# A change to a kernel

A Trainium2 kernel in raw Bass. Each change is traced through the code before it is run; then its result is given, and at the end why.

## The inputs

From the reference program:

~~~python
kernel_name = 'mk_perceiver_d1_seqx_r8_75bda9'
~~~

The reference program's inputs, by name, type and shape:

~~~text
x: float32 [16, 64, 128]
ctx_1024: float32 [16, 1601, 128]
L0_xattn_ln1_g: float32 [128]
L0_xattn_ln1_b: float32 [128]
L0_xattn_ln2_g: float32 [128]
L0_xattn_ln2_b: float32 [128]
L0_xattn_Wq: float32 [128, 1024]
L0_xattn_Wkv: float32 [128, 2048]
L0_xattn_Wo: float32 [1024, 128]
L0_attn_Wq: float32 [256, 128]
L0_attn_Wk: float32 [256, 128]
L0_attn_Wv: float32 [256, 128]
L0_attn_Wo: float32 [128, 256]
L0_attn_lq1: float32 [16, 8]
L0_attn_lk1: float32 [16, 8]
L0_attn_lq2: float32 [16, 8]
L0_attn_lk2: float32 [16, 8]
L0_attn_rms_scale: float32 [16]
L0_ffn_gate_w: float32 [8, 128]
L0_ffn_gate_b: float32 [8]
L0_ffn_expert_w: float32 [8, 128, 128]
L0_ffn_expert_b: float32 [8, 128]
~~~

## The kernel

This version passes the check below. Parts that the changes do not touch are left out, as marked.

~~~python
import concourse.bass as bass
from concourse import mybir
from contextlib import ExitStack
F32 = mybir.dt.float32
F16 = mybir.dt.float16
BF16 = mybir.dt.bfloat16
ALU = mybir.AluOpType
ACT = mybir.ActivationFunctionType
AX = mybir.AxisListType
B, NQ, D = 16, 64, 128
NCTX = 1601
H, DH = 16, 64
COLS = H * NQ
FULL = NCTX // 128
REST = NCTX - FULL * 128
TILES = FULL + 1
UNITS = TILES + 1
LAT = TILES
HALF = COLS // 2
GROUPS = 4
# ... lines 21 to 28 left out
class Turn:
    def __init__(self, off):
        self.off = off
    def plus(self, d):
        return Turn(self.off + d)
    def times(self, per, add=0):
        return per * self.off + add
class Signal:
    def __init__(self, sem, per=1):
        self.sem, self.per = sem, per
# ... lines 39 to 59 stand in the diff
    for u, (early, late) in enumerate(PLAN):
        order += early + ([("ol", 0), ("ol", 1)] if u == LATENTS_AT else []) + late
# ... lines 62 to 72 stand in the diff
              lq1, lk1, lq2, lk2, rms_scale, gate_w, gate_b, expert_w, expert_b, out):
    es = ExitStack()
    with es:
        def sb(name, shape, dt=F32):
            return es.enter_context(nc.sbuf_tensor(name, shape, dt))
        def sem(name, per=1):
            return Signal(es.enter_context(nc.semaphore(name)), per)
        ident = sb("ident", [128, 128])
        ident16 = sb("ident16", [128, 128], F16)
        ones = sb("ones", [128, 128])
        ones16 = sb("ones16", [1, 64], F16)
        rcol = sb("rcol", [128, 8])
        rinv = sb("rinv", [128, 8])
        rb = sb("rb", [128, COLS])
# ... lines 87 to 97 left out
        q_hi = [part(2048 * p, 1024, F16) for p in range(2)]
        q_lo = [part(2048 * p + 1024, 1024, F16) for p in range(2)]
        p_hi = [part(4096 + 1024 * k, 512, F16) for k in range(NPB)]
        p_lo = [part(4608 + 1024 * k, 512, F16) for k in range(NPB)]
# ... lines 102 to 108 left out
        G_hi = sb("G_hi", [128, H, 256], F16)
        G_lo = sb("G_lo", [128, H, 256], F16)
        WO_hi = sb("WO_hi", [128, H, 256], F16)
        WO_lo = sb("WO_lo", [128, H, 256], F16)
# ... lines 113 to 115 left out
        lx = sb("lx", [NQ, B, D])
        lk_hi = sb("lk_hi", [NQ, B, D], F16)
        lk_lo = sb("lk_lo", [NQ, B, D], F16)
        lT = sb("lT", [128, B * NQ])
        lT_hi = sb("lT_hi", [128, B * NQ], F16)
        lT_lo = sb("lT_lo", [128, B * NQ], F16)
        cT_hi = [sb(f"cT_hi{p}", [128, NQ], F16) for p in range(2)]
        cT_lo = [sb(f"cT_lo{p}", [128, NQ], F16) for p in range(2)]
        ck_hi = [sb(f"ck_hi{p}", [NQ, D], F16) for p in range(2)]
        ck_lo = [sb(f"ck_lo{p}", [NQ, D], F16) for p in range(2)]
        raw = [sb(f"raw{p}", [128, TILES, D]) for p in range(2)]
        xk = [sb(f"xk{p}", [128, 2, TILES, D], F16) for p in range(2)]
        xk_hi, xk_lo = ([xk[p][:, k] for p in range(2)] for k in range(2))
        xT_hi = [sb(f"xT_hi{p}", [128, TILES * 128], F16) for p in range(2)]
        xT_lo = [sb(f"xT_lo{p}", [128, TILES * 128], F16) for p in range(2)]
        srow = sb("srow", [1, COLS])
        attnT = sb("attnT", [128, B * NQ])
        st = sb("st", [128, 16, 6])
        sm = sb("sm", [128, 8, 16])
        stc = sb("stc", [128, TILES, 6])
        smc = sb("smc", [128, 8, TILES])
# ... lines 137 to 142 stand in the diff
        wqk_sb = sb("wqk_sb", [128, 2, 2, 128])
        wqkT = sb("wqkT", [128, 2, 2, 128])
        pick16 = sb("pick16", [128, 16])
        pick = sb("pick", [128, 4])
        wv_sb = sb("wv_sb", [128, 2, 128])
        wvaT = sb("wvaT", [128, 256])
# ... lines 149 to 162 left out
        o_hi = lT[:].bitcast(F16).rearrange("p (c n) -> p c n", c=2)
        o_lo = ew[:].rearrange("p e o -> p (e o)").bitcast(F16).rearrange("p (c n) -> p c n", c=2)
        eb = sb("eb", [NE, 128])
        inv_dram = nc.dram_tensor("inv_dram", (2, COLS), F32, kind="Internal").ap()
        S = es.enter_context(nc.psum_tensor("S", [128, 4, 512], F32))
        OA = es.enter_context(nc.psum_tensor("OA", [128, 2, 512], F32))
        WW = es.enter_context(nc.psum_tensor("WW", [128, 2, 512], F32))
        W = [WW[:, k, :] for k in range(2)]
# ... lines 171 to 196 left out
        lat_hi = sem("lat_hi")
        lat_lo = sem("lat_lo")
        rstd_step = sem("rstd_step")
        s_done = sem("s_done", UNITS)
        e_done = sem("e_done", UNITS)
        lo_done = sem("lo_done", UNITS)
# ... lines 203 to 212 stand in the diff
        inv_row = sem("inv_row", 16)
        rb_in = sem("rb_in", 16)
        o_normed = sem("o_normed", 2)
        o_hi_done = sem("o_hi_done", 2)
        o_split = sem("o_split", 2)
        stats_ok = sem("stats_ok")
        normed = sem("normed")
        split_hi = sem("split_hi", GROUPS)
        split = sem("split", GROUPS)
# ... lines 222 to 225 left out
        dve_step = sem("dve_step", 4)
# ... lines 227 to 230 left out
        def load_raw(sp, turn):
            p = turn.off % 2
            b = turn.times(1)
            first, last = ctx_in[b:b + 1, 0:FULL * 128, :], ctx_in[b:b + 1, FULL * 128:NCTX, :]
            sp.dma_start(raw[p][:, 0:FULL, :],
                         first.rearrange("o (p t) d -> p (o t) d", t=FULL)).then_inc(ld_raw[p].sem, 16)
            sp.dma_start(raw[p][0:REST, FULL, :],
                         last.rearrange("o p d -> p (o d)")).then_inc(ld_raw[p].sem, 16)
        FOLDS = 3 * H // 2
        fold_banks = [W[0][:, 0:256], W[1][:, 0:256], OA[:, 0, 0:256], OA[:, 1, 0:256]]
# ... lines 241 to 256 left out
        def bn(turn, t):
            r = rows_of(t)
            return nc.vector.bn_stats(stc[0:r, t, :], raw[turn.off % 2][0:r, t, :])
        def token_group(t, turn, g):
            if g < 3:
                return t[turn.off % 2][:, 4 * g:4 * g + 4, 1:D]
            return t[turn.off % 2][0:REST, FULL:TILES, 1:D]
        def raw_loaded(turn):
# ... lines 265 to 270 stand in the diff
            sp.wait_ge(den_inv.sem, den_inv.upto(turn))
            row = inv_dram[turn.off % 2]
            sp.dma_start(row.rearrange("(p j) -> p j", j=8), rinv[:]).then_inc(inv_row.sem, 16)
            sp.wait_ge(inv_row.sem, landed(turn))
            sp.dma_start(rb[:], row.rearrange("(o n) -> o n", o=1).to_broadcast([128, COLS])).then_inc(rb_in.sem, 16)
        def denominators(eng, vec, turn):
            eng.wait_ge(oa_free.sem, oa_free.upto(turn))
            eng.wait_ge(free["ol"].sem, free["ol"].upto(turn, 1))
            vec.tensor_tensor(srow[:], o_sb[0:1, 0, :], o_sb[0:1, 1, :], ALU.add).then_inc(srow_done.sem, 1)
        def normalise_outputs(eng, vec, turn):
            for k in range(2):
                cols = slice(k * HALF, (k + 1) * HALF)
                eng.wait_ge(rb_in.sem, landed(turn))
# ... lines 284 to 286 left out
        def outputs_low(eng, vec, turn):
            for k in range(2):
                cols = slice(k * HALF, (k + 1) * HALF)
# ... lines 290 to 315 left out
        ex_mm, ex_prod, ex_b, ex_sum, ex_add, ex_odd, ex_out = (
            sem("ex_" + n) for n in ("mm", "prod", "xb", "sum", "add", "odd", "out"))
# ... lines 318 to 322 left out
        LAST = Turn(B - 1)
        LAST_OUT = {("pj", 0): OA[:, 0, :]}
        EARLY = TB - 1
        X1_AT, H_AT = 7, 12
        PJ_TILE, X1_TILE, H_TILE = 1, 2, 3
        def early_bank(k):
            return W[k][:, 0:128 * (4 if k == 0 else EARLY - 4)]
        def early_x1(pe):
            for k in range(2):
                for t in range(4 * k, min(4 * k + 4, EARLY)):
                    ins = nc.tensor.transpose(W[k][:, 128 * (t % 4):128 * (t % 4) + 128],
                                              attnT[:, 128 * t:128 * t + 128], ident[:])
            ins.then_inc(ta["x1t"].sem, 1)
        def early_variances(dve, link):
            wait(dve, "x1t", Turn(0))
            dve.wait_ge(ld_res.sem, 16)
            dve.wait_ge(split.sem, split.upto(LAST, GROUPS - 1))
# ... lines 340 to 344 left out
        def early_columns(pe):
            wait(pe, "h", Turn(0))
            for k in range(2):
                for t in range(4 * k, min(4 * k + 4, EARLY)):
                    ins = nc.tensor.transpose(W[k][:, 128 * (t % 4):128 * (t % 4) + 128], hn[:, t, :], ident[:])
            ins.then_inc(ta["ht"].sem, 1)
        def early_columns_out(act):
            wait(act, "ht", Turn(0))
            act.wait_ge(pv_done.sem, pv_done.upto(LAST.plus(-1), TILES - 1))
            for k in range(2):
                w = 128 * (4 if k == 0 else EARLY - 4)
                ins = nc.scalar.copy(hT[:, 512 * k:512 * k + w], early_bank(k))
            ins.then_inc(ta["hcopy"].sem, 1)
        def inverse_deviation(pool, n):
            pool.wait_ge(var_rdy.sem, n + 1)
            w = B if n < 2 else (EARLY if n == 2 else TB)
# ... lines 361 to 417 left out
        def small_weights_scalar(act, g):
# ... lines 419 to 423 left out
            if g == 0:
                ins = nc.scalar.copy(wqkT[:].rearrange("p k c n -> p (k c n)"), w)
            if g == 1:
                act.wait_ge(rms_rdy.sem, 1)
                nc.scalar.copy(wvaT[:], w[:, 0:256])
                ins = nc.scalar.activation(woaT[:].rearrange("p c n -> p (c n)"), w[:, 256:512], ACT.Copy,
                                           scale=rmsc[:])
            if g == 2:
                ins = nc.scalar.copy(gwT[:], w[:, 0:NE])
# ... lines 433 to 445 left out
        def side_out(item, turn):
            if turn is LAST and item in LAST_OUT:
                return LAST_OUT[item]
            return W[BANK[item]]
        def reciprocals(dve, turn):
            dve.wait_ge(den_col.sem, landed(turn))
# ... lines 452 to 454 left out
        def tail_vector(dve, link):
            def last_residual():
                wait(dve, "x1t", Turn(1))
                x_ = xres[:, EARLY, :]
                link(nc.vector.tensor_tensor(x_, OA[:, 1, 256:384], x_, ALU.add))
                variances(link, range(EARLY, TB))
            def keys(t, src):
# ... lines 462 to 464 left out
                k_ = src.rearrange("p (c n) -> p c n", c=2).unsqueeze(2).to_broadcast([128, 2, 4, 128])
                p_ = pick[:].unsqueeze(1).to_broadcast([128, 2, 4]).unsqueeze(3).to_broadcast([128, 2, 4, 128])
                nc.vector.tensor_tensor(Kx[t.off % 2][:], k_, p_, ALU.mult).then_inc(ta["kx"].sem, 1)
            def maxima(t, k):
                dve.wait_ge(ta["scores"].sem, ta["scores"].upto(t, k))
                src = S[:, 2 * k:2 * k + 2, :].rearrange("p g (k m) -> p (g k) m", m=64)
                nc.vector.tensor_reduce(amx[:, 16 * k:16 * k + 16], src, AX.X, ALU.max).then_inc(ta["max"].sem, 1)
# ... lines 472 to 474 left out
                nc.vector.tensor_tensor(E[t.off % 2][:, 2 * k:2 * k + 2].rearrange("p g c k (a m) -> p (g c k a) m", a=2),
                                        src, bc(amx[:, 16 * k:16 * k + 16], 64), ALU.subtract)\
# ... lines 477 to 518 left out
            for n in range(TB):
# ... lines 520 to 523 left out
                if n + 2 < TB:
                    keys(t.plus(2), W[0][:, 256:512])
# ... lines 526 to 542 left out
            link(nc.vector.tensor_tensor(L(0), W[0][:, 0:64].rearrange("p (t e) -> p t e", t=TB),
                                         gbias[:].unsqueeze(1).to_broadcast([128, TB, NE]), ALU.add))
            def largest(src, dst, tmp, mxi, m2i):
                link(nc.vector.tensor_reduce(g1[:, mxi, :], src, AX.X, ALU.max))
                link(nc.vector.tensor_tensor(tmp, src, bc(g1[:, mxi, :], NE), ALU.is_equal))
# ... lines 548 to 561 left out
            for t in range(TB):
# ... lines 563 to 567 left out
                nc.vector.tensor_tensor(xb[:, t, :], W[t % 2][:, 0:128], xres[:, t, :], ALU.add).then_inc(ex_b.sem, 1)
# ... lines 569 to 599 left out
        def tail_scalar(act, outputs_of_last, outputs_high, projected):
            def queries(t, src):
                wait(act, "projqk", t)
                nc.scalar.copy(Qs[t.off % 2][:].rearrange("p c n -> p (c n)"), src).then_inc(ta["q"].sem, 1)
            def values(t, src):
# ... lines 605 to 609 left out
                v = src.rearrange("p (j h d) -> p j h d", j=2, h=SH)
                for a in range(2):
                    r = slice(64 * a, 64 * a + 64)
                    ins = nc.scalar.copy(Vb[t.off % 2][r, :, :, a, 0:2 * SD], v[r])
# ... lines 614 to 618 left out
            def weights(t, r):
# ... lines 620 to 622 left out
                nc.scalar.copy(ET[t.off % 2][:, r].rearrange("p h n -> p (h n)"), OA[:, r % 2, :])\
                  .then_inc(ta["et_out"].sem, 1)
            def columns_out(t):
                wait(act, "oct_t", t)
                nc.scalar.copy(OcT[:].rearrange("p c n -> p (c n)"), OA[:, 0, 0:256]).then_inc(ta["oct"].sem, 1)
# ... lines 628 to 633 left out
            for n in range(TB):
                t = Turn(n)
                if n + 2 < TB:
                    queries(t.plus(2), W[0][:, 0:256])
                if n + 1 < TB:
                    values(t.plus(1), W[1])
# ... lines 640 to 654 left out
                if n == H_TILE:
                    wait(act, "ht", Turn(1))
                    nc.scalar.copy(hT[:, 128 * EARLY:128 * TB], OA[:, 0, 256:384]).then_inc(ta["hcopy"].sem, 1)
            columns_out(Turn(TB - 1))
            wait(act, "h2t", Turn(0))
            nc.scalar.copy(hT[:], S[:, 0:2, :].rearrange("p a n -> p (a n)")).then_inc(ta["h2copy"].sem, 1)
# ... lines 661 to 663 left out
            nc.scalar.copy(gT[:], OA[0:NE, :, :].rearrange("p a n -> p (a n)")).then_inc(ta["gt"].sem, 1)
        def tail_tensor(pe, side_item, weigh):
            mm = nc.tensor.matmul
            def project(t, dst):
                for k in range(2):
                    for c in range(2):
                        o = 256 * k + 128 * c
                        ins = mm(dst[:, o:o + 128], wqkT[:, k, c, :], tile_cols(hT, t), start=True, stop=True)
                ins.then_inc(ta["projqk"].sem, 1)
            def project_values(t, dst):
                for j in range(2):
                    cols = hT[:, 128 * t.off + 64 * j:128 * t.off + 64 * j + 64]
                    for a in range(2):
                        ins = mm(dst[64 * a:64 * a + 64, 256 * j:256 * j + 256], cols, wvaT[:], start=True, stop=True)
                ins.then_inc(ta["projv"].sem, 1)
            def self_scores(t):
# ... lines 680 to 687 left out
                for k in range(2):
                    if not first(t):
                        pe.wait_ge(ta["shifted"].sem, ta["shifted"].upto(t.plus(-1), k))
                    for g in (2 * k, 2 * k + 1):
                        mm(S[:, g, :], identb[:], mask[:].unsqueeze(1).to_broadcast([128, 8, NQ]),
                           start=True, stop=False)
                    for c in range(2):
                        for j in range(2):
                            for g in (2 * k, 2 * k + 1):
                                r = slice(32 * g, 32 * g + 32)
                                ins = mm(S[64 * j:64 * j + 64, g, 256 * c:256 * c + 256],
# ... lines 699 to 710 left out
            def weigh_values(t):
                wait(pe, "vb", t)
                for r in range(4):
                    pe.wait_ge(ta["et_out"].sem, ta["et_out"].upto(t, r))
                    for h in range(4):
                        c, n = h // 2, 2 * r + h % 2
                        for j in range(2):
                            ins = mm(W[c][64 * j:64 * j + 64, 2 * VW * n:2 * VW * n + 2 * VW],
# ... lines 719 to 727 left out
            def project_out(t):
                wait(pe, "oct", t)
                for c in range(2):
                    ins = mm(OA[:, 1, 0:128], OcT[:, c, :], woaT[:, c, :], start=(c == 0), stop=(c == 1))
                ins.then_inc(ta["proj_o"].sem, 1)
            pe.wait_ge(lo_done.sem, lo_done.upto(LAST, LAT - 1))
            project(Turn(0), S[:, 0, :])
            project_values(Turn(0), S[:, 1, :])
            weigh(LAST, TILES - 1)
            weigh(LAST, LAT)
            project(Turn(1), S[:, 2, :])
            self_scores(Turn(0))
            for n in range(TB):
# ... lines 741 to 743 left out
                if n == 0:
                    pe.wait_ge(oa_free.sem, oa_free.upto(LAST))
                    pe.wait_ge(free["ol"].sem, free["ol"].upto(LAST, 1))
                else:
                    wait(pe, "t12", t.plus(-1))
                if n + 2 < TB:
                    project(t.plus(2), W[0])
                if n + 1 < TB:
                    project_values(t.plus(1), W[1])
                if n > 1:
                    wait(pe, "x2", t.plus(-2))
                if n == PJ_TILE + 1:
                    pe.wait_ge(free["pj"].sem, free["pj"].upto(LAST))
# ... lines 757 to 780 left out
                if n == PJ_TILE:
                    side_item(("pj", 0), LAST)
# ... lines 783 to 791 left out
            for t in range(TB):
                ins = mm(W[0][:, NE * t:NE * t + NE], hT[:, 128 * t:128 * t + 128], gwT[:], start=True, stop=True)
            ins.then_inc(ta["logits"].sem, 1)
            def experts(t):
                if t >= 2:
                    pe.wait_ge(ex_prod.sem, t - 1)
                for c in range(2):
                    mm(S[:, 2 * (t % 2) + c, :], hT[:, 128 * t:128 * t + 128],
                       ew[:, 4 * c:4 * c + 4, :].rearrange("p e o -> p (e o)"), start=True, stop=True)
            def expert_bias(t):
                if t >= 2:
                    pe.wait_ge(ex_b.sem, t - 1)
                mm(W[t % 2][:, 0:128], gT[:, 128 * t:128 * t + 128], eb[:], start=True, stop=True)\
# ... lines 805 to 820 left out
        def _(sp):
            with nc.allow_non_contiguous_dma(reason="columns of gains and biases"):
                for k, v in enumerate((ln1_g, ln1_b, ln2_g, ln2_b)):
                    sp.dma_start(gb[:, k:k + 1], v.rearrange("(p o) -> p o", o=1)).then_inc(ld_gb.sem, 16)
                for k, v in enumerate((ln1_g, ln2_g)):
                    sp.dma_start(g0row[0:1, k, :], v[0:1].rearrange("(o n) -> o n", o=1)).then_inc(ld_gb.sem, 16)
            sp.dma_start(lx[:], x.rearrange("b q d -> q b d")).then_inc(ld_x.sem, 16)
            sp.dma_start(wq_sb[:], Wq).then_inc(ld_w.sem, 16)
            sp.dma_start(wkv_sb[:], Wkv).then_inc(ld_w.sem, 16)
            sp.dma_start(wo_sb[:], Wo.rearrange("(n p) d -> p n d", p=128)).then_inc(ld_w.sem, 16)
            load_raw(sp, Turn(0))
            load_raw(sp, Turn(1))
            for k, wt in enumerate((aWq, aWk)):
                sp.dma_start(wqk_sb[:, k], wt.rearrange("(c p) d -> p c d", p=128)).then_inc(ld_a.sem, 16)
            sp.dma_start(wv_sb[:], aWv.rearrange("(c p) d -> p c d", p=128)).then_inc(ld_a.sem, 16)
            sp.dma_start(woa_sb[:], aWo).then_inc(ld_a.sem, 16)
            for k, v in enumerate((lq1, lk1, lq2, lk2)):
                sp.dma_start(lv[:, k, :], v.rearrange("h (o d) -> o (h d)", o=1).to_broadcast([128, 128]))\
                  .then_inc(ld_a.sem, 16)
            with nc.allow_non_contiguous_dma(reason="one scale per row"):
                for h in range(8):
                    sp.dma_start(rmsc[16 * h:16 * h + 16, :], rms_scale.rearrange("(p o) -> p o", o=1))\
                      .then_inc(ld_a.sem, 16)
# ... lines 844 to 860 stand in the diff
            for t in range(TB):
                done = ex_odd if t % 2 else ex_add
                sp.wait_ge(done.sem, t // 2 + 1)
                sp.dma_start(out[2 * t:2 * t + 2].rearrange("j q d -> (j q) d"), xb[:, t, :]).then_inc(ex_out.sem, 16)
            sp.wait_ge(ex_out.sem, 16 * TB)
        @block.vector
        def _(dve):
# ... lines 868 to 870 left out
                ins.then_inc(dve_link.sem, 1)
                dve.wait_ge(dve_link.sem, chain[0])
            def statistics(turn, u):
                if u == 0:
                    dve.wait_ge(ld_raw[turn.off % 2].sem, raw_loaded(turn))
                    if turn.off > 0:
# ... lines 877 to 889 stand in the diff
                if g == 0:
                    dve.wait_ge(normed.sem, normed.upto(turn))
                    if turn.off >= 2:
                        dve.wait_ge(pv_done.sem, pv_done.upto(turn.plus(-2), TILES - 1))
                nc.vector.tensor_copy(token_group(xk_hi, turn, g), token_group(raw, turn, g)).then_inc(split_hi.sem, 1)
            nc.vector.memset(st[:], 0.0)
# ... lines 896 to 908 left out
                ins = nc.vector.tensor_copy(fold[:, k, 0:1], gb[:, 2 * k + 1:2 * k + 2])
            ins.then_inc(folded.sem, 1)
            dve.wait_ge(ld_x.sem, 16)
            for rnd in range(2):
                for b in range(B):
                    ins = nc.vector.bn_stats(st[0:NQ, b, :], lx[:, b, :])
# ... lines 915 to 921 stand in the diff
                    nc.vector.tensor_reduce(amax[:, 0:1], wvT[:].rearrange("p n c -> p (n c)"), AX.X, ALU.max,
                                            apply_absolute_value=True)
                    nc.vector.tensor_reduce(amax[:, 1:2], wo_sb[:].rearrange("p n c -> p (n c)"), AX.X, ALU.max,
                                            apply_absolute_value=True).then_inc(amax_rdy.sem, 1)
                dve.wait_ge(rstd_rdy.sem, rnd + 1)
                for b in range(B):
# ... lines 928 to 950 left out
            for g in range(GROUPS):
# ... lines 952 to 963 left out
            def queries_low(turn, c):
                dve.wait_ge(q_hi_done.sem, q_hi_done.upto(turn, c))
                cols = slice(c * HALF, (c + 1) * HALF)
                p = turn.off % 2
                nc.vector.tensor_tensor(q_lo[p][:, cols], W[BANK[("q", c)]], q_hi[p][:, cols], ALU.subtract)\
                  .then_inc(free["q"].sem, 1)
            def maxima(turn, n):
                dve.wait_ge(pe_item["m"].sem, pe_item["m"].upto(turn, n))
                r, c = M_ORDER[n]
                if n == 0 and turn.off > 0:
                    dve.wait_ge(m16_done.sem, m16_done.upto(turn.plus(-1)))
                width = 512 if c < 3 else REST + NQ
                nc.vector.tensor_reduce(mx[:, r, c:c + 1], W[BANK[("m", n)]][:, 0:width], AX.X, ALU.max)\
                  .then_inc(free["m"].sem, 1)
# ... lines 978 to 984 stand in the diff
                dve.wait_ge(e_done.sem, e_done.upto(turn, u))
                src = S[0:r, 2 * (u % 2):2 * (u % 2) + 2, :].rearrange("p a n -> p (a n)")
                nc.vector.tensor_tensor(p_lo[k][0:r, :], src, p_hi[k][0:r, :], ALU.subtract)\
                  .then_inc(lo_done.sem, 1)
            def slot(b, prep=True, post=True, stats=True):
                nxt = b.plus(1)
                for u in range(UNITS):
                    if stats:
                        statistics(b.plus(2), u)
                    for kind, k in PLAN[u][0] + PLAN[u][1]:
                        if kind == "q" and prep:
                            queries_low(nxt, k)
                        if kind == "m" and prep:
                            maxima(nxt, k)
                    if u == RECIPROCALS_AT and post:
# ... lines 1000 to 1003 left out
                        normalise_tiles(dve, range(EARLY), 3).then_inc(ta["h"].sem, 1)
                    low_part(b, u)
                    if prep and u < 2:
                        split_high(nxt, 2 * u)
                        split_high(nxt, 2 * u + 1)
            for early, late in PLAN:
# ... lines 1010 to 1017 stand in the diff
                        maxima(Turn(0), k)
                        if k in WO_AFTER:
                            h = WO_AFTER[k]
                            dve.wait_ge(ev_w.sem, FOLDS + H + h + 1)
                            nc.vector.scalar_tensor_tensor(WO_lo[:, h, :], wo_banks[h % 4], wscale[:, 0:1],
# ... lines 1023 to 1026 left out
            for b in range(1, B - 3):
                slot(Turn(b))
            slot(Turn(B - 3))
            slot(Turn(B - 2), stats=False)
            slot(LAST, prep=False, stats=False)
            tail_vector(dve, link)
        @block.gpsimd
        def _(pool):
# ... lines 1035 to 1040 stand in the diff
            nc.gpsimd.affine_select(out=ident[:], in_=ident[:], compare_op=ALU.not_equal, fill=1.0, base=0,
                                    pattern=[[-1, 128]], channel_multiplier=1).then_inc(consts.sem, 1)
            pool.wait_ge(consts.sem, 1)
            nc.gpsimd.tensor_copy(identb[:], ident[:])
            nc.gpsimd.tensor_copy(ident16[:], ident[:]).then_inc(consts.sem, 1)
            nc.gpsimd.affine_select(out=pick16[:], in_=pick16[:], compare_op=ALU.is_ge, fill=0.0, base=0,
# ... lines 1047 to 1056 left out
            for p in range(2):
                nc.gpsimd.memset(xk_hi[p][:, :, 0:1], 1.0)
                ins = nc.gpsimd.memset(xk_lo[p][:, :, 0:1], 0.0)
            ins.then_inc(pool_link.sem, 1)
            pool.wait_ge(pool_link.sem, 4)
            def inverse_deviation_ctx(turn):
                pool.wait_ge(stats_ok.sem, stats_ok.upto(turn))
                nc.gpsimd.tensor_tensor(smc[:, 1, :], smc[:, 7, :], mhalf[:, 0:TILES], ALU.pow)\
# ... lines 1065 to 1068 left out
            def split_tokens(turn):
                for g in range(GROUPS):
                    lo, hi, f = token_group(xk_lo, turn, g), token_group(xk_hi, turn, g), token_group(raw, turn, g)
                    pool.wait_ge(split_hi.sem, split_hi.upto(turn, g))
                    nc.gpsimd.tensor_tensor(lo, f, hi, ALU.subtract).then_inc(split.sem, 1)
# ... lines 1074 to 1077 left out
            def current_T(turn):
                p = turn.off % 2
                if turn.off >= 2:
                    pool.wait_ge(s_done.sem, s_done.upto(turn.plus(-2), LAT))
                nc.gpsimd.tensor_copy(cT_hi[p][:], at64(lT_hi, turn))
                nc.gpsimd.tensor_copy(cT_lo[p][:], at64(lT_lo, turn)).then_inc(curT.sem, 1)
            def current_k(turn):
                p = turn.off % 2
                if turn.off >= 2:
                    pool.wait_ge(pv_done.sem, pv_done.upto(turn.plus(-2), LAT))
                nc.gpsimd.tensor_copy(ck_hi[p][:], at_batch(lk_hi, turn))
                nc.gpsimd.tensor_copy(ck_lo[p][:], at_batch(lk_lo, turn)).then_inc(curk.sem, 1)
            def slot(b, prep=True, post=True, stats=True):
                if prep:
# ... lines 1092 to 1115 left out
            for b in range(1, B - 3):
                slot(Turn(b))
            slot(Turn(B - 3))
            slot(Turn(B - 2), stats=False)
            slot(LAST, prep=False, stats=False)
            tail_gpsimd(pool)
        @block.scalar
        def _(act):
            for n in range(FOLDS + H):
                act.wait_ge(pe_w.sem, n + 1)
                if n < FOLDS:
                    hp, kind = n // 3, n % 3
                    dst = (wqT[:, hp, :], wkT[:, hp, :], wvT[:, hp, :])[kind]
                    ins = nc.scalar.copy(dst, fold_bank(n)[:, 128:256] if kind == 0 else fold_bank(n))
# ... lines 1130 to 1132 left out
            def normalise(turn, tiles):
                if tiles[0] == 0:
                    act.wait_ge(rstd_ctx.sem, rstd_ctx.upto(turn))
                x_ = raw[turn.off % 2]
                for t in tiles:
                    r = rows_of(t)
                    ins = nc.scalar.activation(x_[0:r, t, :], x_[0:r, t, :], ACT.Identity, bias=smc[0:r, 2, t:t + 1],
                                               scale=smc[0:r, 1, t:t + 1])
                if tiles[-1] == TILES - 1:
                    ins.then_inc(normed.sem, 1)
            normalise(Turn(0), range(TILES))
            act.wait_ge(lat_cp.sem, 1)
            nc.scalar.copy(lT_hi[:], lT[:]).then_inc(lat_hi.sem, 1)
# ... lines 1146 to 1149 left out
                                     ACT.Copy, scale=sigma[:, 1:2]).then_inc(g_hi_rdy.sem, 1)
            def outputs_high(turn, k):
                act.wait_ge(o_normed.sem, o_normed.upto(turn, k))
                cols = slice(k * HALF, (k + 1) * HALF)
                nc.scalar.copy(o_hi[:, :, cols], o_sb[:, :, cols]).then_inc(o_hi_done.sem, 1)
            def queries_high(turn, c):
# ... lines 1156 to 1171 stand in the diff
                if not (turn.off == 0 and u < NPB):
                    act.wait_ge(pv_done.sem, pv_done.upto(turn, u - NPB))
                src = S[0:r, 2 * (u % 2):2 * (u % 2) + 2, :].rearrange("p a n -> p (a n)")
                nc.scalar.activation(p_hi[k][0:r, :], src, ACT.Exp, scale=sigma[0:r, 0:1])
            def exponentials_full(turn, u):
                r = rows_of(u)
                src = S[0:r, 2 * (u % 2):2 * (u % 2) + 2, :].rearrange("p a n -> p (a n)")
                nc.scalar.activation(src, src, ACT.Exp, scale=sigma[0:r, 0:1]).then_inc(e_done.sem, 1)
            def outputs(turn):
                act.wait_ge(pv_done.sem, pv_done.upto(turn, TILES - 1))
                nc.scalar.copy(o_sb[:, 0, :], OA[:].rearrange("p a n -> p (a n)")).then_inc(oa_free.sem, 1)
            def latent_outputs(turn):
                act.wait_ge(pv_done.sem, pv_done.upto(turn, LAT))
                for k in range(2):
                    nc.scalar.copy(o_sb[:, 1, k * HALF:(k + 1) * HALF], W[BANK[("ol", k)]])\
                      .then_inc(free["ol"].sem, 1)
            def projected(turn):
                act.wait_ge(pe_item["pj"].sem, pe_item["pj"].upto(turn))
                dst = attnT[:, 64 * turn.off:64 * turn.off + 64]
                nc.scalar.activation(dst, side_out(("pj", 0), turn)[:, 0:NQ], ACT.Copy, scale=wscale[:, 1:2])\
                  .then_inc(free["pj"].sem, 1)
            def side_item(item, nxt, old, prep, post):
# ... lines 1194 to 1201 stand in the diff
                    projected(old)
            def slot(b, prep=True, post=True, stats=True):
                nxt, old = b.plus(1), b.plus(-1)
                for u in range(UNITS):
                    early, late = PLAN[u]
                    exponentials_high(b, u)
                    for item in early:
                        side_item(item, nxt, old, prep, post)
# ... lines 1210 to 1214 left out
                    if u in OUTPUTS_HIGH_AT and post:
                        outputs_high(old, OUTPUTS_HIGH_AT[u])
                    for item in late:
                        side_item(item, nxt, old, prep, post)
                    if b is LAST and u == H_AT:
                        early_columns_out(act)
                    if stats and u in NORMALISE_AT:
                        normalise(b.plus(2), NORMALISE_AT[u])
            for early, late in PLAN:
                for item in early + late:
# ... lines 1225 to 1234 left out
                    if item == ("m", MAXIMA // 2):
                        normalise(Turn(1), range(TILES))
            slot(Turn(0), post=False)
            for b in range(1, B - 3):
                slot(Turn(b))
            slot(Turn(B - 3))
            slot(Turn(B - 2), stats=False)
            slot(LAST, prep=False, stats=False)
# ... lines 1243 to 1247 left out
        def _(pe):
            mm = nc.tensor.matmul
            pe.wait_ge(folded.sem, 1)
            pe.wait_ge(ld_w.sem, 48)
            for n in range(FOLDS):
                hp, kind = n // 3, n % 3
                if n >= 4:
                    pe.wait_ge(ev_w.sem, n - 3)
                w = (wq_sb[:, 128 * hp:128 * hp + 128], wkv_sb[:, 128 * hp:128 * hp + 128],
                     wkv_sb[:, H * DH + 128 * hp:H * DH + 128 * hp + 128])[kind]
                mm(fold_bank(n), w, fold[:].rearrange("p k d -> p (k d)"), start=True, stop=True)\
                    .then_inc(pe_w.sem, 1)
            for n in range(FOLDS, FOLDS + H):
# ... lines 1261 to 1263 left out
                mm(fold_bank(n), wqT[r, h // 2, :], wkT[r, h // 2, :], start=True, stop=True).then_inc(pe_w.sem, 1)
            pe.wait_ge(lat_rdy.sem, 1)
            for b in range(B):
# ... lines 1267 to 1271 left out
            def output_map(h):
# ... lines 1273 to 1275 left out
                for c in (0, 128):
                    ins = mm(wo_banks[h % 4][:, c:c + 128], wvT[r, h // 2, c:c + 128], wo_sb[r, h // 2, :],
# ... lines 1278 to 1280 left out
            def bank_free(item, turn):
                if turn is LAST and item in LAST_OUT:
                    return
                bank = BANK[item]
                if bank in last_user:
                    (kind, k), t = last_user[bank]
                    pe.wait_ge(free[kind].sem, free[kind].upto(t, k))
                last_user[bank] = (item, turn)
            def side_item(item, turn):
                kind, k = item
                w, p = side_out(item, turn), turn.off % 2
                bank_free(item, turn)
                if kind == "q":
                    if k == 0:
                        pe.wait_ge(curT.sem, curT.upto(turn))
                    for j in range(8):
                        h, c, dst = 8 * (k % 2) + j, 128 * (k // 2), w[:, 64 * j:64 * j + 64]
# ... lines 1298 to 1317 stand in the diff
                    else:
                        mm(w[:, 0:REST], rows, xT_hi[p][:, 1536:1536 + REST], start=True, stop=True)
                        ins = mm(w[:, REST:REST + NQ], q_hi[p][:, COLS + 128 * r:COLS + 128 * r + 128], cT_hi[p][:],
# ... lines 1321 to 1329 stand in the diff
                        h, c = n // 2, n % 2
                        whi, wlo = (t_[:, h, 128 * c:128 * c + 128] for t_ in (WO_hi, WO_lo))
                        ohi, olo = (t_[:, c, 64 * h:64 * h + 64] for t_ in (o_hi, o_lo))
                        mm(w[:, 0:NQ], whi, ohi, start=n == 0, stop=False)
                        mm(w[:, 0:NQ], whi, olo, start=False, stop=False)
                        ins = mm(w[:, 0:NQ], wlo, ohi, start=False, stop=n == 2 * H - 1)
                ins.then_inc(pe_item[kind].sem, 1)
            def scores(turn, u):
                p, r = turn.off % 2, rows_of(u)
# ... lines 1339 to 1346 stand in the diff
                    hi, lo, qc = cT_hi[p][:], cT_lo[p][:], COLS
                cols = [slice(qc + HALF * k, qc + HALF * k + HALF) for k in range(2)]
                for k in range(2):
                    mm(score_bank(u, k)[0:r], hi, q_hi[p][:, cols[k]], start=True, stop=False)
                for k in range(2):
                    mm(score_bank(u, k)[0:r], hi, q_lo[p][:, cols[k]], start=False, stop=False)
                if u == LAT:
                    for k in range(2):
                        mm(score_bank(u, k)[0:r], ones16[:], q_hi[p][0:1, HALF * k:HALF * k + HALF],
                           start=False, stop=False)
                for k in range(2):
                    ins = mm(score_bank(u, k)[0:r], lo, q_hi[p][:, cols[k]], start=False, stop=True)
                ins.then_inc(s_done.sem, 1)
            def weigh(turn, u):
                p, r, kb = turn.off % 2, rows_of(u), pbuf(turn, u)
# ... lines 1362 to 1364 left out
                if u < LAT:
                    hi, lo, first, last = xk_hi[p][0:r, u, :], xk_lo[p][0:r, u, :], u == 0, u == TILES - 1
                    dst = [OA[:, k, :] for k in range(2)]
                else:
                    pe.wait_ge(curk.sem, curk.upto(turn))
                    hi, lo, first, last = ck_hi[p][:], ck_lo[p][:], True, True
                    for k in range(2):
                        bank_free(("ol", k), turn)
                    dst = [W[BANK[("ol", k)]] for k in range(2)]
                ph, pl = p_hi[kb], p_lo[kb]
                cols = [slice(HALF * k, HALF * k + HALF) for k in range(2)]
                for k in range(2):
                    mm(dst[k], hi, ph[0:r, cols[k]], start=first, stop=False)
                for k in range(2):
                    mm(dst[k], hi, pl[0:r, cols[k]], start=False, stop=False)
                for k in range(2):
                    ins = mm(dst[k], lo, ph[0:r, cols[k]], start=False, stop=last)
                ins.then_inc(pv_done.sem, 1)
            def slot(b, prep=True, post=True):
                nxt, old = b.plus(1), b.plus(-1)
                def side_items(items):
                    for item in items:
                        if item[0] in PREP and prep:
                            side_item(item, nxt)
                        if item[0] not in PREP and post:
                            side_item(item, old)
                for u in range(UNITS):
                    scores(b, u)
                    side_items(PLAN[u][0])
                    if u >= 2:
                        weigh(b, u - 2)
                    elif post and u == 0:
                        weigh(old, TILES - 1)
                    elif post and u == LATENTS_AT:
                        weigh(old, LAT)
                    side_items(PLAN[u][1])
                    if b is LAST and u == X1_AT:
                        pe.wait_ge(free["pj"].sem, free["pj"].upto(Turn(2 * EARLY - 1)))
# ... lines 1403 to 1406 left out
            for early, late in PLAN:
                for item in early + late:
                    if item[0] in PREP:
# ... lines 1410 to 1417 left out
            for b in range(1, B - 3):
                slot(Turn(b))
            slot(Turn(B - 3))
            slot(Turn(B - 2))
            slot(LAST, prep=False)
# ... lines 1423 to 1427 left out
def kernel(**inputs):
# ... lines 1429 to 1433 left out
    for name in _INS:
        a = np.ascontiguousarray(inputs[name])
        arrays[name] = a
        args.append(nc.dram_tensor(name, a.shape, mybir.dt.from_np(a.dtype), kind="ExternalInput").ap())
    args.append(nc.dram_tensor("out", (B, NQ, D), F32, kind="ExternalOutput").ap())
    perceiver(nc, *args)
    return run_bass_kernel_spmd(nc, [arrays], core_ids=[0]).results[0]["out"]
~~~

## The check

Each version is built for the chip and then run in the instruction-level simulator with its race detector on. The run must end, and the outputs must be finite and agree with the reference within bounds. A version can fail by a data race, a semaphore race, a deadlock, NaN or inf, wrong values, a read of memory that it has not written, or a refusal by the build. The simulator fills memory that was never written with NaN and refuses most reads of bytes that still belong to an earlier tile.

## Change 1, to the kernel above

~~~diff
--- before.py
+++ after.py
@@ -39,21 +39,29 @@
     def upto(self, turn, k=0):
         return turn.times(self.per, k + 1)
 MAXIMA = 32
-M_ORDER = [(r, 0) for r in range(8)]
+LONG = [(r, c) for c in range(3) for r in range(8)]
+SHORT = [(r, 3) for r in range(8)]
+M_ORDER = LONG[0:6]
 for _k in range(8):
-    M_ORDER += [(2 * _k % 8, 1 + _k // 4), ((2 * _k + 1) % 8, 1 + _k // 4), (_k, 3)]
-assert sorted(M_ORDER) == [(r, c) for r in range(8) for c in range(4)]
+    M_ORDER += LONG[2 * _k + 6:2 * _k + 8] + SHORT[_k:_k + 1]
+M_ORDER += LONG[22:24]
+assert sorted(M_ORDER) == sorted(LONG + SHORT)
 def some(first, count):
     return [("m", n) for n in range(first, first + count)]
 PLAN = [([], []),
         ([], []),
-        ([("q", 0)], [("q", 1)]),
-        ([("t", 0)], some(0, 1)),
-        ([("t", 1)] + some(1, 1), some(2, 2)),
-        ([("t", 2)] + some(4, 1), [("q", 2)] + some(5, 1)),
-        ([("t", 3)] + some(6, 1), [("q", 3)] + some(7, 1))]
-PLAN += [(some(4 * u - 20, 2), some(4 * u - 18, 2)) for u in range(7, 13)]
-PLAN += [([("mt", 0), ("mt", 1)], [("pj", 0)])]
+        ([], []),
+        ([("q", 0), ("q", 1)], some(0, 1)),
+        (some(1, 2), some(3, 2)),
+        ([("q", 2), ("q", 3)], some(5, 1)),
+        (some(6, 2), some(8, 2)),
+        (some(10, 2), some(12, 2)),
+        (some(14, 2), some(16, 1)),
+        (some(17, 2), some(19, 2)),
+        (some(21, 2), some(23, 1)),
+        (some(24, 2), some(26, 2)),
+        (some(28, 2), some(30, 2)),
+        ([("mt", 0)], [("pj", 0)])]
 LATENTS_AT = 1
 def bank_of_items():
     order = []
@@ -62,11 +70,12 @@
     return {item: n % 2 for n, item in enumerate(order)}
 BANK = bank_of_items()
 assert BANK[("ol", 0)] != BANK[("ol", 1)]
-STATS_AT = {0: range(0, 3), 1: range(3, 6), 2: range(6, 10), 3: range(10, 13)}
-NORMALISE_AT = {7: range(0, 3), 8: range(3, 6), 11: range(6, 9), 12: range(9, 13)}
-RECIPROCALS_AT = 5
-OUTPUTS_HIGH_AT = {9: 0, 10: 1}
-PREP = ("q", "t", "m", "mt")
+STATS_AT = {0: range(0, 4), 1: range(4, 7), 2: range(7, 11), 3: range(11, 13)}
+COMBINE_AT = 5
+NORMALISE_AT = {6: [0], 7: [1, 2], 8: [3, 4, 5], 9: [6], 10: [7], 11: [8, 9], 12: [10, 11], 13: [12]}
+RECIPROCALS_AT = 6
+OUTPUTS_HIGH_AT = {10: 0, 11: 1}
+PREP = ("q", "m", "mt")
 def rows_of(u):
     return 128 if u < FULL else (REST if u == FULL else NQ)
 def perceiver(nc, x, ctx_in, ln1_g, ln1_b, ln2_g, ln2_b, Wq, Wkv, Wo, aWq, aWk, aWv, aWo,
@@ -137,6 +146,7 @@
         mhalf = sb("mhalf", [128, 16])
         mx = sb("mx", [128, 8, 4])
         m16 = sb("m16", [128, 8], F16)
+        m_rows = sb("m_rows", [8, 128], F16)
         xres = raw[0][:, 0:TB, :]
         hn = raw[1][:, 0:TB, :]
         hT = xk[0][:].rearrange("p k t d -> p (k t d)")[:, 0:2 * B * NQ].bitcast(F32)
@@ -203,10 +213,14 @@
         pv_done = sem("pv_done", UNITS)
         oa_free = sem("oa_free")
         pe_item = {k: sem("pe_" + k, n) for k, n in
-                   (("q", 4), ("t", 4), ("m", MAXIMA), ("mt", 2), ("pj", 1))}
+                   (("q", 4), ("m", MAXIMA), ("mt", 1), ("pj", 1))}
         q_hi_done = sem("q_hi_done", 4)
-        free = {"q": sem("q_lo_done", 4), "t": sem("t_copied", 4), "m": sem("m_reduced", MAXIMA),
-                "mt": sem("m_row", 2), "ol": sem("ol_copied", 2), "pj": sem("pj_copied", 1)}
+        free = {"q": sem("q_lo_done", 4), "m": sem("m_reduced", MAXIMA),
+                "mt": sem("m_row", 1), "ol": sem("ol_copied", 2), "pj": sem("pj_copied", 1)}
+        xt_first = sem("xt_first", 16)
+        xt_second = sem("xt_second", 16)
+        xt_low = sem("xt_low", 16)
+        row_in = sem("row_in", 16)
         den_col = sem("den_col", 16)
         den_scaled = sem("den_scaled")
         den_inv = sem("den_inv")
@@ -265,6 +279,22 @@
             return 32 * (turn.off // 2) + 32
         def landed(turn):
             return turn.times(16, 16)
+        def transposes(sp, turn):
+            p = turn.off % 2
+            def columns(t, lo, hi):
+                return t[p][:, 128 * lo:128 * hi].rearrange("q (t k) -> q t k", k=128)
+            if turn.off >= 2:
+                sp.wait_ge(s_done.sem, s_done.upto(turn.plus(-2), LAT))
+            sp.wait_ge(split_hi.sem, split_hi.upto(turn, 1))
+            sp.dma_start(columns(xT_hi, 0, 8), xk_hi[p][:, 0:8], transpose=True).then_inc(xt_first.sem, 16)
+            sp.wait_ge(split_hi.sem, split_hi.upto(turn, GROUPS - 1))
+            sp.dma_start(columns(xT_hi, 8, TILES), xk_hi[p][:, 8:TILES], transpose=True).then_inc(xt_second.sem, 16)
+            sp.wait_ge(split.sem, split.upto(turn, GROUPS - 1))
+            sp.dma_start(columns(xT_lo, 0, TILES), xk_lo[p][:], transpose=True).then_inc(xt_low.sem, 16)
+        def shift_rows(sp, turn):
+            sp.wait_ge(free["mt"].sem, free["mt"].upto(turn))
+            sp.dma_start(q_hi[turn.off % 2][0:1, 0:COLS].rearrange("o (r n) -> o r n", r=8), m_rows[:])\
+              .then_inc(row_in.sem, 16)
         def inverse_rows(sp, turn):
             sp.wait_ge(srow_done.sem, srow_done.upto(turn))
             sp.dma_start(rcol[:], srow[:].rearrange("o (p j) -> o p j", j=8)).then_inc(den_col.sem, 16)
@@ -844,17 +874,20 @@
             sp.dma_start(gw_sb[:], gate_w).then_inc(ld_a.sem, 16)
             sp.dma_start(gbias[:], gate_b.rearrange("(o e) -> o e", o=1).to_broadcast([128, NE])).then_inc(ld_a.sem, 16)
             sp.dma_start(eb[:], expert_b).then_inc(ld_a.sem, 16)
-            sp.wait_ge(split.sem, split.upto(Turn(0), GROUPS - 1))
+            transposes(sp, Turn(0))
             load_raw(sp, Turn(2))
+            shift_rows(sp, Turn(0))
             for b in range(B):
-                if b + 3 <= B:
-                    sp.wait_ge(split.sem, split.upto(Turn(b + 1), GROUPS - 1))
+                if b + 1 < B:
+                    transposes(sp, Turn(b + 1))
                 if b + 3 < B:
                     load_raw(sp, Turn(b + 3))
                 if b + 3 == B:
                     sp.dma_start(xres[:], x.rearrange("(t j) q d -> (j q) t d", j=2)).then_inc(ld_res.sem, 16)
                 if b > 0:
                     inverse_rows(sp, Turn(b - 1))
+                if b + 1 < B:
+                    shift_rows(sp, Turn(b + 1))
             inverse_rows(sp, LAST)
             sp.wait_ge(free["pj"].sem, free["pj"].upto(LAST))
             sp.dma_start(ew[:], expert_w.rearrange("e d o -> d e o")).then_inc(ld_ew.sem, 16)
@@ -877,13 +910,15 @@
                         dve.wait_ge(normed.sem, normed.upto(turn.plus(-1)))
                 for t in STATS_AT.get(u, ()):
                     ins = bn(turn, t)
-                if u == 3:
-                    k = [0]
+                    if t == TILES - 1:
+                        ins.then_inc(dve_step.sem, 1)
+                if u == COMBINE_AT:
+                    dve.wait_ge(dve_step.sem, dve_step.upto(turn))
+                    k = [1]
                     def step(ins):
                         ins.then_inc(dve_step.sem, 1)
                         dve.wait_ge(dve_step.sem, dve_step.upto(turn, k[0]))
                         k[0] += 1
-                    step(ins)
                     last = stats_combine(128, TILES, step, half=-0.5, st=stc, sm=smc)
                     last.then_inc(stats_ok.sem, 1)
             def split_high(turn, g):
@@ -915,7 +950,7 @@
                 link(ins)
                 stats_combine(NQ, B, link).then_inc(var_rdy.sem, 1)
                 if rnd == 0:
-                    for u in range(4):
+                    for u in range(COMBINE_AT + 1):
                         statistics(Turn(0), u)
                 if rnd == 1:
                     dve.wait_ge(ev_w.sem, FOLDS)
@@ -978,7 +1013,7 @@
                 if n == MAXIMA - 1:
                     dve.wait_ge(free["m"].sem, free["m"].upto(turn, n))
                     if turn.off > 0:
-                        dve.wait_ge(pe_item["mt"].sem, pe_item["mt"].upto(turn.plus(-1), 1))
+                        dve.wait_ge(pe_item["mt"].sem, pe_item["mt"].upto(turn.plus(-1)))
                     nc.vector.tensor_reduce(m16[:], mx[:], AX.X, ALU.max, negate=True).then_inc(m16_done.sem, 1)
             def low_part(turn, u):
                 r, k = rows_of(u), pbuf(turn, u)
@@ -1010,8 +1045,8 @@
                 for kind, k in early + late:
                     if kind == "q":
                         queries_low(Turn(0), k)
-                    if (kind, k) == ("t", 0):
-                        for u in range(4):
+                    if (kind, k) == ("q", 3):
+                        for u in range(COMBINE_AT + 1):
                             statistics(Turn(1), u)
                         small_weights_vector(dve, link)
                     if kind == "m":
@@ -1035,6 +1070,8 @@
             nc.gpsimd.memset(sm[:].rearrange("p a b -> p (a b)"), 1.0)
             nc.gpsimd.memset(mhalf[:], -0.5)
             nc.gpsimd.memset(pick16[:], 1.0)
+            for p in range(2):
+                nc.gpsimd.memset(xk[p][:, :, FULL, :], 0.0)
             nc.gpsimd.memset(mask[:], 0.0).then_inc(pool_link.sem, 1)
             nc.gpsimd.memset(ident[:], 0.0).then_inc(pool_link.sem, 1)
             pool.wait_ge(pool_link.sem, 2)
@@ -1156,16 +1193,11 @@
                 act.wait_ge(pe_item["q"].sem, pe_item["q"].upto(turn, c))
                 p = turn.off % 2
                 nc.scalar.copy(q_hi[p][:, c * HALF:(c + 1) * HALF], W[BANK[("q", c)]]).then_inc(q_hi_done.sem, 1)
-            def transposed(turn, g):
-                act.wait_ge(pe_item["t"].sem, pe_item["t"].upto(turn, g))
-                p, w = turn.off % 2, (512 if g < 3 else REST)
-                src = W[BANK[("t", g)]].bitcast(F16)
-                nc.scalar.copy(xT_hi[p][:, 512 * g:512 * g + w], src[:, 0:w])
-                nc.scalar.copy(xT_lo[p][:, 512 * g:512 * g + w], src[:, 512:512 + w]).then_inc(free["t"].sem, 1)
             def shift_row(turn, k):
                 act.wait_ge(pe_item["mt"].sem, pe_item["mt"].upto(turn, k))
-                nc.scalar.copy(q_hi[turn.off % 2][0:1, k * HALF:(k + 1) * HALF], W[BANK[("mt", k)]][0:1, :])\
-                  .then_inc(free["mt"].sem, 1)
+                if turn.off > 0:
+                    act.wait_ge(row_in.sem, landed(turn.plus(-1)))
+                nc.scalar.copy(m_rows[:], W[BANK[("mt", k)]].bitcast(F16)[0:8, 0:128]).then_inc(free["mt"].sem, 1)
             def exponentials_high(turn, u):
                 r, k = rows_of(u), pbuf(turn, u)
                 act.wait_ge(s_done.sem, s_done.upto(turn, u))
@@ -1194,8 +1226,6 @@
                 kind, k = item
                 if kind == "q" and prep:
                     queries_high(nxt, k)
-                if kind == "t" and prep:
-                    transposed(nxt, k)
                 if kind == "mt" and prep:
                     shift_row(nxt, k)
                 if kind == "pj" and post:
@@ -1298,20 +1328,14 @@
                         mm(dst, G_hi[:, h, c:c + 128], cT_hi[p][:], start=True, stop=False)
                         mm(dst, G_hi[:, h, c:c + 128], cT_lo[p][:], start=False, stop=False)
                         ins = mm(dst, G_lo[:, h, c:c + 128], cT_hi[p][:], start=False, stop=True)
-                if kind == "t":
-                    pe.wait_ge(split.sem, split.upto(turn, k))
-                    w16 = w.bitcast(F16)
-                    for t in (range(4 * k, 4 * k + 4) if k < 3 else [FULL]):
-                        r = rows_of(t)
-                        for x_, o in ((xk_hi, 0), (xk_lo, 512)):
-                            c = o + 128 * (t - 4 * k)
-                            ins = nc.tensor.transpose(w16[:, c:c + r], x_[p][0:r, t, :], ident16[0:r, 0:r])
                 if kind == "m":
                     r, c = M_ORDER[k]
                     if r % 4 == 0 and c in (0, 3):
                         pe.wait_ge(q_hi_done.sem, q_hi_done.upto(turn, r // 4 + (2 if c == 3 else 0)))
-                    if r == 0:
-                        pe.wait_ge(free["t"].sem, free["t"].upto(turn, c))
+                    if (r, c) == (0, 0):
+                        pe.wait_ge(xt_first.sem, landed(turn))
+                    if (r, c) in ((0, 2), (0, 3)):
+                        pe.wait_ge(xt_second.sem, landed(turn))
                     rows = q_hi[p][:, 128 * r:128 * r + 128]
                     if c < 3:
                         ins = mm(w, rows, xT_hi[p][:, 512 * c:512 * c + 512], start=True, stop=True)
@@ -1321,9 +1345,7 @@
                                  start=True, stop=True)
                 if kind == "mt":
                     pe.wait_ge(m16_done.sem, m16_done.upto(turn))
-                    for j in range(4):
-                        ins = mm(w[0:1, 128 * j:128 * j + 128], m16[:, 4 * k + j:4 * k + j + 1], ident16[:],
-                                 start=True, stop=True)
+                    ins = nc.tensor.transpose(w.bitcast(F16)[0:8, 0:128], m16[:], ident16[:])
                 if kind == "pj":
                     pe.wait_ge(o_split.sem, o_split.upto(turn, 1))
                     for n in range(2 * H):
@@ -1339,8 +1361,9 @@
                 if not (turn.off == 0 and u < 2):
                     pe.wait_ge(lo_done.sem, lo_done.upto(turn, u - 2))
                 if u == 0:
-                    pe.wait_ge(free["mt"].sem, free["mt"].upto(turn, 1))
+                    pe.wait_ge(row_in.sem, landed(turn))
                     pe.wait_ge(free["q"].sem, free["q"].upto(turn, 3))
+                    pe.wait_ge(xt_low.sem, landed(turn))
                 if u < LAT:
                     hi, lo, qc = xT_hi[p][:, 128 * u:128 * u + r], xT_lo[p][:, 128 * u:128 * u + r], 0
                 else:
~~~

### Trace

1. Hunks in order.
- Plan: `M_ORDER` rebuilt, "t" items gone, q moved to u=3 and 5, one "mt". `BANK` shifts.
- Constants: stats at 0..3, `COMBINE_AT` 5, `NORMALISE_AT`, reciprocals at 6, outputs high at 10 and 11.
- `m_rows` [8,128] F16 is new.
- Semaphores: pe/free "t" gone, "mt" per 1, new `xt_first/xt_second/xt_low/row_in` per 16.
- SP: `transposes` (three DMA transposes xk→xT) and `shift_rows` (m_rows→q_hi row 0), with a new loop.
- DVE: stats split, "mt" wait, prologue anchor ("q",3).
- Pool: tile FULL of xk zeroed.
- ACT: `transposed` removed, `shift_row` copies to `m_rows`.
- PE: "t" removed, new waits in "m", "mt" is a transpose, `scores` waits row_in and xt_low.

2. Plan counts. 14 entries against UNITS = 13+1. Maxima are 1+4+1+4+4+3+4+3+4+4 = 32. `M_ORDER` has 6 + 8×3 + 2 = 32, and `LONG[22:24]` completes it. Order: n=0..7 are (0..7,0), n=8 (0,3), n=9 (0,1), n=20 (4,3), n=21 (0,2), n=31 (7,2).

3. Do the maxima wait for their operands? n=0 waits q_hi 0 and xt_first (tiles 0..7, columns 0..1023, hence c=0 and c=1). n=4 waits q_hi 1. n=8 waits q_hi 2 and xt_second (tiles 8..12), so c=3 and later c=2 are covered. n=20 waits q_hi 3. The q2/q3 matmuls at u=5 precede n=8 at u=6. All reads have a landed writer.

4. Banks. Order is ol0, ol1, q0, q1, m0..m4, q2, q3, m5..m31, mt, pj: 40 items. mt is index 38, bank 0; pj is index 39, bank 1 (old: index 44, bank 0). `bank_free` follows `last_user`, so each reuse waits for its evacuator: ol0(next) on free mt, ol1(next) on free pj. A q bank is freed by `queries_low`, which waits q_hi_done, so ACT has read it too.

5. Does pj in bank 1 hurt the last slot? PE's `early_columns` fills W[0] and W[1] there, ACT reads both, and pj(14) follows at u=13. Lines 1403 to 1406 are left out and hold whatever wait stands there. The hcopy increment comes only after both copies, and pj already landed in one of these banks before. The printed lines show no bank-specific guard that the move would bypass. In the tail, W is written after free ol(LAST,1), and ol1(LAST) waits free pj(14).

6. Transposes, turn 0. SP waits split_hi ≥ 2 (tiles 0..7), then ≥ 4, then split ≥ 4. Source `xk_hi[p][:, 0:8]` is [k=128, 8, q=128], destination [q, t, k]: outer and last dims swap, tile by tile. 2-byte dtype, 128 partitions, SBUF destination, SP issue; offsets 3328 and 2048 bytes are multiples of 32. These meet the X-bar constraints of the Trainium skill's DMA page. It warns of two transposing streams; all three are on SP, one stream. How the builder reads a 3-D transpose it does not say; the shapes admit the needed reading.

7. Is tile FULL fully written? Rows 65..127 come from `memset(xk[p][:, :, FULL, :], 0.0)`; column 0 is later set to 1.0/0.0 after `pool_link ≥ 2`. DVE writes 0:65 only after normed, hence after rstd_ctx, hence after Pool's `pool_link ≥ 4`. The same chain orders SP's read behind split_hi. No NaN enters.

8. Can xT be overwritten early? Turn t waits s_done(t-2, LAT); PE's maxima for t-2 are earlier in its in-order queue. Can xk be overwritten while a DMA reads it? `split_high(t)` waits pv_done(t-2, 12); PE had waited xt_first, xt_second and xt_low of t-2 before those. `split_tokens` follows split_hi. Closed, and the same waits replace the removed split wait for `weigh`: xt_low was issued after split(turn,3).

9. Two DMAs sharing xt_low in flight could let a wait pass early. xt_low(1) needs split_hi(1), made in slot 0 after `low_part(0,0)`, which needs e_done(0,0), then s_done(0,0), then `xt_low ≥ 16`. So xt_low(0) has landed; the first two likewise. A middle turn b+1 has the same chain through slot b. For row_in, ACT's copy for turn t waits `landed(t-1)`, and the next DMA waits free mt(t). Each wait has one increment.

10. Shift row. m16 [128,8] F16 by ident16 gives [8,128] F16 in W[0], output dtype equal to input; ACT may read F16 PSUM. m_rows[r,n] is the shift of column 128r+n, and the DMA's "o (r n)" places it there. Its rank differs from [8,128], but 1024 elements match, as with rcol [128,8] against srow [1,128,8]. q_hi row 0's readers, the maxima and `queries_low`, precede m16_done. `scores` waits row_in. m16 reuse waits pe mt(t-1), index 0 with per 1. The new transpose needs ident16, made by Pool before the stats chain that leads to xt_first.

11. Stats. Tiles 0-3, 4-6, 7-10, 11-12 make 13. The last bn increments dve_step to 4·off+1; combine waits that and starts k=1, so the count stays 4 per turn. smc is rewritten after normed(turn-1), waited for at u=0. Normalise lists cover 0..12, 12 last.

12. Cycle through SP? In iteration b, transposes(b+1) need split(b+1) from slot b, reached through scores(b,0), which needs row_in(b), issued at the end of iteration b-1. inverse_rows(b-1) needs slot b's reciprocals at u=6, reached with maxima 0..9, which need only xt_first/second(b+1), already issued. shift_rows(b+1) waits mt at u=13, which depends on m16 at u=12, ahead of `low_part(12)`. scores(b,13) needs lo_done 11. ACT's normalise at u=6 follows DVE's combine at u=5. No cycle appears. load_raw(b+3) and xres follow split(b+1).

13. Prologue. DVE now runs `small_weights_vector` after q3. ACT's g=1 waits rms_rdy; its place in lines 1225 to 1234 is left out. If it stood before queries_high(3) it would deadlock, but nothing printed puts it there. DVE's statistics(1) need only normed(0) and a loaded raw.

14. Weighing. The riskiest new accesses are the DMA transposes, closed by `xt_*` waits at `landed(turn)` and by s_done(t-2, LAT). What remains uncertain is the 3-D transpose reading and the hidden prologue and last-slot lines. The forecast is a pass.

Verdict before the run: it passes the check (chance of passing: 77 in 100).

### Result

The version passed the check. It also gave the right result on a Trainium2 chip.

## Why change 1 passed

A near version failed with a data race:

~~~text
RaceCondition: Serialization hazard (Pool instruction with Q7 core 4 writing SBUF partitions 64-79 then Pool instruction with Q7 core 0 writing SBUF partitions 64-79): the earlier instruction is Pool instruction #7 and engine Pool is only synchronized with Pool instructions through #4 when the current instruction issues; two Q7 cores both reading, or both writing, the same 16 SBUF partitions at the same time can corrupt data and hang the Pool engine (seen on trn2 hardware). Make the Pool engine wait for the earlier instruction's completion before it issues the current one.
Earlier instruction:
[cut]
~~~

From that version to this one:

~~~diff
--- before.py
+++ after.py
@@ -1072,5 +1072,5 @@
             nc.gpsimd.memset(pick16[:], 1.0)
             for p in range(2):
-                nc.gpsimd.memset(xk[p][64:128, :, FULL, :], 0.0)
+                nc.gpsimd.memset(xk[p][:, :, FULL, :], 0.0)
             nc.gpsimd.memset(mask[:], 0.0).then_inc(pool_link.sem, 1)
             nc.gpsimd.memset(ident[:], 0.0).then_inc(pool_link.sem, 1)
~~~

The place where the near version broke is the zeroing of tile FULL on Pool. The passing line is `nc.gpsimd.memset(xk[p][:, :, FULL, :], 0.0)`. It starts at partition 0, so Q7 core 4 serves partitions 64-79, as it does for `nc.gpsimd.memset(pick16[:], 1.0)` just before it and `mask` after it.

The near version wrote `xk[p][64:128, :, FULL, :]`. Cores are counted from the operand's start partition, so there core 0 writes 64-79. The message reports exactly that: core 4 writing 64-79, then core 0 writing 64-79, with Pool synchronized only through #4 when the earlier instruction is #7. The earlier one is likely the `pick16` memset, since it directly precedes; the message does not name the pair. The bytes need not overlap: the same 16 partitions suffice, and no wait stands between.

The deciding rule comes from the message. The Trainium skill's GPSIMD page supports the part that consecutive Pool instructions are no barrier between cores.

Full height costs nothing in correctness: in rows 0 to 64, columns 1 to 127 are overwritten later by `split_high` and `split_tokens`, behind `normed`, which follows Pool's `pool_link` waits, and column 0 is set by Pool's own later memsets.

The trace in hindsight. The forecast was right. Steps 3, 8, 9 and 12 carry the verdict: they close the transposes' reads, overwrites, shared counts and cycles. Step 7 covers the memset only for NaN and write order; it never asks which Q7 core serves which partitions, so the nearest risk went unexamined. The result settles the doubt in step 6 about the 3-D transpose, and the pass also answers the left-out lines that steps 5 and 13 leaned on.

To carry over. When a Pool instruction is added beside others with no wait between them, compare the start partitions of their operands: where their partitions overlap, a start that differs from the neighbour's can give the same 16 partitions to a different Q7 core, even in a different buffer.
